# Reordered end of the pipeline: the last tiles' schedule on all engines and the bank used for warm-up matmuls

A Trainium2 kernel in raw Bass, reviewed for correctness before it was run.

## The reference

~~~python
import numpy as np
import jax
import jax.numpy as jnp
def _softmax(x, axis=-1):
    return jax.nn.softmax(x, axis=axis)
def _gelu(x):
    return jax.nn.gelu(x, approximate=True)
def _silu(x):
    return jax.nn.silu(x)
def _sigmoid(x):
    return jax.nn.sigmoid(x)
def _layernorm(x, axis=-1, eps=1e-05):
    m = jnp.mean(x, axis=axis, keepdims=True)
    v = jnp.var(x, axis=axis, keepdims=True)
    return (x - m) / jnp.sqrt(v + eps)
def _scatter_add(tgt, idx, src, axis=0):
    return tgt.at[idx].add(src)
def _segment_sum(src, seg, n):
    return jax.ops.segment_sum(src, seg, n)
kernel_name = 'mk_adj_resnorm_d1_adj_r2_c26ffe'
def setup_inputs(seed: int=0):
    np.random.seed(seed)
    _w = jnp.asarray
    def _rec_inputs():
        import jax
        import jax.numpy as jnp
        _gk = jax.random.key(seed)
        x = 7.22e-05 + 1 * jax.random.normal(jax.random.fold_in(_gk, 1), (128, 64, 512), jnp.float32)
        _a = jax.random.bernoulli(jax.random.fold_in(_gk, 2), 0.125, (128, 64, 64))
        _a = jnp.logical_or(_a, jnp.eye(64, dtype=bool))
        adj = _a.astype(jnp.int32)
        return (x, adj)
    x, adj = _rec_inputs()
    def _L0_gnn_setup():
        import jax, jax.numpy as jnp
        import numpy as np
        import math
        D_MODEL = 512
        N_HEADS = 16
        D_HEAD = D_MODEL // N_HEADS
        B, S = (4, 1024)
        key = jax.random.key(seed)
        ks = jax.random.split(key, 10)
        x = jax.random.normal(ks[0], (B, S, D_MODEL), dtype=jnp.float32)
        mask = jax.random.randint(ks[1], (B, S, S), 0, 2, dtype=jnp.int32)
        eye = jnp.eye(S, dtype=jnp.int32)[None]
        mask = jnp.maximum(mask, eye)
        std = 1.0 / math.sqrt(D_MODEL)
        Wq = jax.random.normal(ks[2], (D_MODEL, D_MODEL), dtype=jnp.float32) * std
        Wk = jax.random.normal(ks[3], (D_MODEL, D_MODEL), dtype=jnp.float32) * std
        Wv = jax.random.normal(ks[4], (D_MODEL, D_MODEL), dtype=jnp.float32) * std
        Wo = jax.random.normal(ks[5], (D_MODEL, D_MODEL), dtype=jnp.float32) * std
        bq = jnp.zeros((D_MODEL,), dtype=jnp.float32)
        bk = jnp.zeros((D_MODEL,), dtype=jnp.float32)
        bv = jnp.zeros((D_MODEL,), dtype=jnp.float32)
        bo = jnp.zeros((D_MODEL,), dtype=jnp.float32)
        return {'x': x, 'mask': mask, 'Wq': Wq, 'bq': bq, 'Wk': Wk, 'bk': bk, 'Wv': Wv, 'bv': bv, 'Wo': Wo, 'bo': bo}
    _L0_gnn_all = _L0_gnn_setup()
    _L0_gnn_in = {k: v for k, v in _L0_gnn_all.items() if k in ('Wq', 'bq', 'Wk', 'bk', 'Wv', 'bv', 'Wo', 'bo')}
    del _L0_gnn_all
    return {'x': x, 'adj': adj, 'L0_gnn_Wq': _L0_gnn_in['Wq'], 'L0_gnn_bq': _L0_gnn_in['bq'], 'L0_gnn_Wk': _L0_gnn_in['Wk'], 'L0_gnn_bk': _L0_gnn_in['bk'], 'L0_gnn_Wv': _L0_gnn_in['Wv'], 'L0_gnn_bv': _L0_gnn_in['bv'], 'L0_gnn_Wo': _L0_gnn_in['Wo'], 'L0_gnn_bo': _L0_gnn_in['bo']}
def reference(x, adj, L0_gnn_Wq, L0_gnn_bq, L0_gnn_Wk, L0_gnn_bk, L0_gnn_Wv, L0_gnn_bv, L0_gnn_Wo, L0_gnn_bo):
    import jax
    import jax.numpy as jnp
    def _L0_gnn_ref(x, mask, Wq, bq, Wk, bk, Wv, bv, Wo, bo):
        import jax, jax.numpy as jnp
        import numpy as np
        import math
        D_MODEL = 512
        N_HEADS = 16
        D_HEAD = D_MODEL // N_HEADS
        B, S = (4, 1024)
        b, s, _ = x.shape
        scale = 1.0 / math.sqrt(D_HEAD)
        def heads(t):
            return t.reshape(b, s, N_HEADS, D_HEAD).transpose(0, 2, 1, 3)
        q = heads(x @ Wq + bq)
        k = heads(x @ Wk + bk)
        v = heads(x @ Wv + bv)
        scores = jnp.einsum('bhqd,bhkd->bhqk', q, k) * scale
        scores = jnp.where(mask[:, None] == 0, -jnp.inf, scores)
        attn = jax.nn.softmax(scores, axis=-1)
        out = jnp.einsum('bhqk,bhkd->bhqd', attn, v)
        out = out.transpose(0, 2, 1, 3).reshape(b, s, D_MODEL)
        return out @ Wo + bo
    x = _layernorm(x + _L0_gnn_ref(x, adj, L0_gnn_Wq, L0_gnn_bq, L0_gnn_Wk, L0_gnn_bk, L0_gnn_Wv, L0_gnn_bv, L0_gnn_Wo, L0_gnn_bo), axis=-1)
    return x
_drawn_inputs = setup_inputs
def setup_inputs(seed=0):
    import zlib
    import numpy as np
    out = dict(_drawn_inputs(seed))
    spreads = {'L0_gnn_bq': (0.0, 0.1),
     'L0_gnn_bk': (0.0, 0.1),
     'L0_gnn_bv': (0.0, 0.1),
     'L0_gnn_bo': (0.0, 0.1)}
    factors = {}
    for name, (base, spread) in spreads.items():
        noise = np.random.default_rng([zlib.crc32(name.encode()), seed]).standard_normal(out[name].shape)
        drawn = base * np.exp(spread * noise) if base else spread * noise
        out[name] = jnp.asarray(drawn.astype(out[name].dtype))
    for name, factor in factors.items():
        out[name] = (out[name] * factor).astype(out[name].dtype)
    return out
~~~

## The kernel before

This version passed the check below.

~~~python
from contextlib import ExitStack
import concourse.bass as bass
from concourse import mybir
F32 = mybir.dt.float32
F32R = mybir.dt.float32r
I32 = mybir.dt.int32
ALU = mybir.AluOpType
ACT = mybir.ActivationFunctionType
AX_X = mybir.AxisListType.X
P = 128
GRAPHS, NODES, D = 128, 64, 512
HEADS = 16
DH = D // HEADS
KC = D // P
HC = P // DH
SQ = 32
TILES = GRAPHS * NODES // P
GT = 4
GROUPS = TILES // GT
SCALE = float(DH) ** -0.5
EPS = 1e-5
MASKED = -3.0e38
DMA = 16
LOOP = 2 * GT
START = [("k", 0), ("q", 2), ("k", 1), ("q", 3), ("k", 2), ("k", 3)]
LAST = TILES - GT
UNITS = {LAST - 4: (0, 1), LAST - 3: (2,), LAST - 2: (3,), LAST - 1: (4, 5), LAST: (6,), LAST + 1: (7,)}
WARM_START, WARM_PT, WARM_OT = 9, 18, 5
def wait_for(eng, sem, count):
    if not isinstance(count, int) or count > 0:
        eng.wait_ge(sem, count)
def attention_kernel(nc, xt_dram, x_dram, adj_dram, w_dram, b_dram, out_dram):
    ctx = ExitStack()
    with ctx:
        def sb(name, shape, dt=F32):
            return ctx.enter_context(nc.sbuf_tensor(name, shape, dt))
        def sem(name):
            return ctx.enter_context(nc.semaphore(name))
        w_hi = [sb(f"w{n}_hi", [P, KC, D], F32R) for n in "qkvo"]
        w_lo = [sb(f"w{n}_lo", [P, KC, D], F32R) for n in "qkvo"]
        x_raw = sb("x_raw", [P, 2, KC, D])
        x_hi = sb("x_hi", [P, 2, KC, D], F32R)
        x_lo = sb("x_lo", [P, 2, KC, D], F32R)
        qt = sb("qt", [P, 2, KC, D])
        kt = sb("kt", [P, 2, KC, D])
        v = sb("v", [P, 2, D])
        row = sb("row", [P, 4, D])
        soft = sb("soft", [P, 2, HEADS * NODES])
        pt = sb("pt", [P, HEADS, NODES])
        ot_hi = sb("ot_hi", [P, KC, P], F32R)
        ot_lo = sb("ot_lo", [P, KC, P], F32R)
        adj = sb("adj", [P, 2, GT, NODES], I32)
        bias = sb("bias", [P, 2, GT, NODES])
        bq = sb("bq", [P, KC])
        bk = sb("bk", [P, KC])
        bv = sb("bv", [P, D])
        bo = sb("bo", [P, D])
        top = sb("top", [P, 2, HEADS])
        total = sb("total", [P, 2, HEADS])
        inverse = sb("inverse", [P, 2, HEADS])
        stats = sb("stats", [P, 2, 6])
        moments = sb("moments", [P, 2, 2])
        shifted = sb("shifted", [P, 2, 1])
        rstd = sb("rstd", [P, 2, 1])
        eps = sb("eps", [P, 1])
        minus_half = sb("minus_half", [P, 1])
        psum_s = ctx.enter_context(nc.psum_tensor("psum_s", [P, 4, D], F32))
        psum_o = ctx.enter_context(nc.psum_tensor("psum_o", [P, 2, D], F32))
        psum_v = ctx.enter_context(nc.psum_tensor("psum_v", [P, D], F32))
        psum_k = ctx.enter_context(nc.psum_tensor("psum_k", [P, D], F32))
        psum_y, psum_q = psum_o[:, 0], psum_o[:, 1]
        wq_in = [sem(f"wq_in{n}") for n in range(KC)]
        wk_in = [sem(f"wk_in{n}") for n in range(KC)]
        x0_in = [sem(f"x0_in{n}") for n in range(KC)]
        w_in = {2: sem("wv_in"), 3: sem("wo_in")}
        b_in = sem("b_in")
        x_in = [sem("x_in0"), sem("x_in1")]
        adj_in = [sem("adj_in0"), sem("adj_in1")]
        row_in = [sem(f"row_in{n}") for n in range(4)]
        stored = [sem(f"stored{n}") for n in range(4)]
        w_hi_done = sem("w_hi_done")
        w_lo_done = sem("w_lo_done")
        const_done, warm_done = sem("const_done"), sem("warm_done")
        x_hi_done = sem("x_hi_done")
        x_lo_done = sem("x_lo_done")
        q_proj, k_proj = sem("q_proj"), sem("k_proj")
        q_done, k_done = sem("q_done"), sem("k_done")
        bias_done = sem("bias_done")
        v_proj, v_done = sem("v_proj"), sem("v_done")
        scored = sem("scored")
        masked = sem("masked")
        topped = sem("topped")
        centred = sem("centred")
        exped = sem("exped")
        summed = sem("summed")
        inverted = sem("inverted")
        normed = sem("normed")
        squares_done = sem("squares_done")
        pt_done = sem("pt_done")
        mixed = sem("mixed")
        ot_hi_done = sem("ot_hi_done")
        ot_lo_done = sem("ot_lo_done")
        y_proj = sem("y_proj")
        row_biased = sem("row_biased")
        row_added = sem("row_added")
        row_stats = sem("row_stats")
        row_moments = sem("row_moments")
        row_shifted = sem("row_shifted")
        row_rstd = sem("row_rstd")
        row_done = sem("row_done")
        pe_went_on, dve_went_on, pool_went_on = sem("pe_went_on"), sem("dve_went_on"), sem("pool_went_on")
        w_raw = [qt[:, 1], kt[:, 1], row[:, :, :], soft[:, :, :].rearrange("p a (c n) -> p (a c) n", n=D)]
        def by_head(ap):
            return ap.rearrange("p (h k) -> p h k", k=NODES)
        def run_slots(eng, slot, peeled):
            for c in range(GT):
                slot(0, c)
            with eng.Fori(0, (GROUPS - 1 - peeled) // 2) as i:
                for c in range(GT, GT + LOOP):
                    slot(i, c)
            for c in range(TILES - peeled * GT, TILES + 2):
                slot(0, c)
        def centre(eng, ops, i, c):
            eng.wait_ge(topped, 8 * i + c + 1)
            ops.tensor_tensor(by_head(soft[:, c % 2, :]), by_head(soft[:, c % 2, :]),
                              top[:, c % 2, :].unsqueeze(2).to_broadcast([P, HEADS, NODES]),
                              ALU.subtract).then_inc(centred, 1)
        def norm(eng, ops, i, c):
            eng.wait_ge(inverted, 8 * i + c + 1)
            ops.tensor_tensor(by_head(soft[:, c % 2, :]), by_head(soft[:, c % 2, :]),
                              inverse[:, c % 2, :].unsqueeze(2).to_broadcast([P, HEADS, NODES]),
                              ALU.mult).then_inc(normed, 1)
        block = ctx.enter_context(nc.Block())
        @block.sync
        def _(sp):
            def load_x(i, c):
                g, buf = 2 * i + c // GT, c // GT % 2
                sp.dma_start(x_raw[:, buf], xt_dram[g]).then_inc(x_in[buf], DMA)
            def load_adj(i, c):
                g, buf = 2 * i + c // GT, c // GT % 2
                sp.dma_start(adj[:, buf], adj_dram[g]).then_inc(adj_in[buf], DMA)
            def load_row(i, c):
                if c >= 4:
                    sp.wait_ge(stored[c % 4], DMA * (2 * i + c // 4))
                sp.dma_start(row[:, c % 4], x_dram[8 * i + c]).then_inc(row_in[c % 4], DMA)
            for kc in range(KC):
                sp.dma_start(w_raw[0][:, kc, :], w_dram[0][:, kc, :]).then_inc(wq_in[kc], DMA)
                sp.dma_start(x_raw[:, 0, kc, :], xt_dram[0, :, kc, :]).then_inc(x0_in[kc], DMA)
            for kc in range(KC):
                sp.dma_start(w_raw[1][:, kc, :], w_dram[1][:, kc, :]).then_inc(wk_in[kc], DMA)
            for dst, src in zip((bq, bk, bv, bo), b_dram):
                sp.dma_start(dst[:, :], src).then_inc(b_in, DMA)
            sp.dma_start(w_raw[2], w_dram[2]).then_inc(w_in[2], DMA)
            load_adj(0, 0)
            load_x(0, GT)
            sp.dma_start(w_raw[3], w_dram[3]).then_inc(w_in[3], DMA)
            sp.wait_ge(x_hi_done, KC)
            sp.wait_ge(x_lo_done, KC)
            load_x(0, 2 * GT)
            sp.wait_ge(w_hi_done, 3 * KC)
            sp.wait_ge(w_lo_done, 3 * KC)
            load_row(0, 0)
            def slot(i, c):
                T = 8 * i + c
                if c % GT == 0 and c < TILES - GT:
                    wait_for(sp, bias_done, 2 * i + c // GT)
                    load_adj(i, c + GT)
                if c % GT == 0 and c < TILES - 3 * GT:
                    sp.wait_ge(x_hi_done, T + 2 * GT)
                    sp.wait_ge(x_lo_done, T + 2 * GT)
                    load_x(i, c + 3 * GT)
                if c < TILES - 1:
                    load_row(i, c + 1)
                if c >= 2:
                    sp.wait_ge(row_done, T - 1)
                    sp.dma_start(out_dram[T - 2], row[:, (c - 2) % 4]).then_inc(stored[(c - 2) % 4], DMA)
            run_slots(sp, slot, 3)
            for n in range(4):
                sp.wait_ge(stored[n], DMA * TILES // 4)
        @block.tensor
        def _(pe):
            def split_matmul(out, kc, left_hi, left_lo, right_hi, right_lo):
                nc.tensor.matmul(out, left_hi, right_hi, start=kc == 0, stop=False)
                nc.tensor.matmul(out, left_hi, right_lo, start=False, stop=False)
                return nc.tensor.matmul(out, left_lo, right_hi, start=False, stop=kc == KC - 1)
            def project_v(i, c, kc):
                T, buf, at = 8 * i + c, c // GT % 2, slice(c % GT * P, (c % GT + 1) * P)
                if kc == 0:
                    if c == 0:
                        pe.wait_ge(k_done, KC)
                        pe.wait_ge(w_hi_done, 3 * KC)
                        pe.wait_ge(w_lo_done, 3 * KC)
                    wait_for(pe, v_done, T)
                last = split_matmul(psum_v[:, :], kc, x_hi[:, buf, kc, at], x_lo[:, buf, kc, at],
                                    w_hi[2][:, kc, :], w_lo[2][:, kc, :])
                if kc == KC - 1:
                    last.then_inc(v_proj, 1)
            def project_q_chunk(i, c, kc, bank):
                buf, m = c // GT % 2, slice(c % GT * P, (c % GT + 1) * P)
                return split_matmul(bank, kc, w_hi[0][:, kc, m], w_lo[0][:, kc, m],
                                    x_hi[:, buf, kc, :], x_lo[:, buf, kc, :])
            def project_q(i, c):
                if c < 2 * GT:
                    pe.wait_ge(q_done, c)
                for kc in range(KC):
                    last = project_q_chunk(i, c, kc, psum_q)
                last.then_inc(q_proj, 1)
            def project_k(i, c, bank=psum_k[:, :]):
                J, buf, m = 8 * i + c, c // GT % 2, slice(c % GT * P, (c % GT + 1) * P)
                if c != 3:
                    wait_for(pe, k_done, J)
                if c % GT == 0 and c > 0:
                    pe.wait_ge(x_hi_done, J + GT)
                    pe.wait_ge(x_lo_done, J + GT)
                for kc in range(KC):
                    if c == 0:
                        pe.wait_ge(w_hi_done, KC + kc + 1)
                        pe.wait_ge(w_lo_done, KC + kc + 1)
                    last = split_matmul(bank, kc, w_hi[1][:, kc, m], w_lo[1][:, kc, m],
                                        x_hi[:, buf, kc, :], x_lo[:, buf, kc, :])
                last.then_inc(k_proj, 1)
            def project_unit(n):
                buf, half, w, proj = LAST // GT % 2, n // 4 * 2 * P, 1 - n % 2, (k_proj, q_proj)[n % 2]
                if n == 0:
                    pe.wait_ge(x_hi_done, TILES)
                    pe.wait_ge(x_lo_done, TILES)
                pe.wait_ge((q_done, k_done)[n % 2], LAST + (n + 1) // 2)
                for m in (n // 2 % 2 * 2, n // 2 % 2 * 2 + 1):
                    for kc in range(KC):
                        last = split_matmul(psum_k[:, m % 2 * 2 * P:(m % 2 + 1) * 2 * P], kc,
                                            w_hi[w][:, kc, m * P:(m + 1) * P], w_lo[w][:, kc, m * P:(m + 1) * P],
                                            x_hi[:, buf, kc, half:half + 2 * P], x_lo[:, buf, kc, half:half + 2 * P])
                last.then_inc(proj, 1)
            def score(i, c, kc):
                T, buf, t = 8 * i + c, c // GT % 2, c % GT
                if t == 0 and c < LAST:
                    pe.wait_ge(q_done, T + kc + 1)
                    pe.wait_ge(k_done, T + kc + 1)
                elif t % 2 == 0 and c >= LAST:
                    pe.wait_ge(q_done, LAST + t + kc // 2 + 1)
                    pe.wait_ge(k_done, LAST + t + kc // 2 + 1)
                if kc == 0:
                    wait_for(pe, masked, T)
                for graph in range(2):
                    rows = slice(t * P + graph * NODES, t * P + (graph + 1) * NODES)
                    for r in range(HC):
                        f = slice(r * DH, (r + 1) * DH)
                        last = nc.tensor.matmul(
                            psum_s[graph * NODES:(graph + 1) * NODES, r, kc * NODES:(kc + 1) * NODES],
                            qt[f, buf, kc, rows], kt[f, buf, kc, rows], start=True, stop=True)
                if kc == KC - 1:
                    last.then_inc(scored, 1)
            def mix(i, c):
                T = 8 * i + c
                pe.wait_ge(pt_done, T + 1)
                pe.wait_ge(v_done, T + 1)
                wait_for(pe, row_added, T)
                if c == 0:
                    pe.wait_ge(q_done, GT + 2)
                elif c < LAST - GT:
                    pe.wait_ge(q_done, T + GT + 1)
                pe.sem_inc(pe_went_on, 1)
                for kc in range(KC):
                    for r in range(HC):
                        h = kc * HC + r
                        for graph in range(2):
                            keys = slice(graph * NODES, (graph + 1) * NODES)
                            last = nc.tensor.matmul(
                                psum_o[r * DH:(r + 1) * DH, graph, kc * NODES:(kc + 1) * NODES],
                                v[keys, c % 2, h * DH:(h + 1) * DH], pt[keys, r * KC + kc, :],
                                start=True, stop=True)
                last.then_inc(mixed, 1)
            def project_out(i, c):
                T = 8 * i + c
                pe.wait_ge(ot_hi_done, T + 1)
                pe.wait_ge(ot_lo_done, T + 1)
                if c == 0:
                    pe.wait_ge(w_hi_done, 4 * KC)
                    pe.wait_ge(w_lo_done, 4 * KC)
                for kc in range(KC):
                    last = split_matmul(psum_y, kc, ot_hi[:, kc, :], ot_lo[:, kc, :],
                                        w_hi[3][:, kc, :], w_lo[3][:, kc, :])
                last.then_inc(y_proj, 1)
            def slot(i, c):
                if c < TILES:
                    score(i, c, 0)
                    score(i, c, 1)
                    score(i, c, 2)
                    project_v(i, c, 0)
                    project_v(i, c, 1)
                    score(i, c, 3)
                if c == 1:
                    project_q(0, 1 + GT)
                elif 2 <= c <= TILES:
                    if c == TILES:
                        pe.wait_ge(v_done, TILES)
                        keep_warm(WARM_PT)
                    mix(i, c - 1)
                if c < TILES:
                    project_v(i, c, 2)
                    project_v(i, c, 3)
                if c == 1:
                    mix(0, 0)
                if c < LAST - GT:
                    project_k(i, c + GT)
                elif len(UNITS.get(c, ())) > 1:
                    project_unit(UNITS[c][0])
                elif c == TILES:
                    keep_warm(WARM_OT)
                if 1 <= c <= TILES:
                    project_out(i, c - 1)
                if c < LAST - GT and c != 1:
                    project_q(i, c + GT)
                elif c in UNITS:
                    project_unit(UNITS[c][-1])
            def keep_warm(count):
                for _ in range(count):
                    nc.tensor.matmul(psum_v[:, :], w_hi[3][:, 0, 0:P], w_hi[3][:, 0, :], start=True, stop=True)
            pe.wait_ge(warm_done, 1)
            keep_warm(WARM_START)
            for kc in range(KC):
                pe.wait_ge(w_hi_done, kc + 1)
                pe.wait_ge(w_lo_done, kc + 1)
                pe.wait_ge(x_hi_done, kc + 1)
                pe.wait_ge(x_lo_done, kc + 1)
                first = project_q_chunk(0, 0, kc, psum_q)
                second = project_q_chunk(0, 1, kc, psum_y)
            first.then_inc(q_proj, 1)
            second.then_inc(q_proj, 1)
            for project, c in START:
                if project == "q":
                    project_q(0, c)
                elif c < 3:
                    project_k(0, c)
                else:
                    project_k(0, c, psum_v[:, :])
            run_slots(pe, slot, 3)
        @block.scalar
        def _(act):
            def split_x(i, c):
                buf, t = c // GT % 2, c % GT
                if t == 0:
                    act.wait_ge(x_in[buf], DMA * (i + c // GT // 2 + (1 if buf else 0)))
                    if c >= 2 * GT:
                        act.wait_ge(q_proj, 8 * i + c - GT)
                if c >= 2 * GT:
                    act.wait_ge(v_proj, 8 * i + c - 2 * GT + 1)
                rows = slice(t * P, (t + 1) * P)
                nc.scalar.copy(x_hi[:, buf, :, rows], x_raw[:, buf, :, rows]).then_inc(x_hi_done, 1)
            def read_q(i, c, bank=psum_q):
                J, buf, m = 8 * i + c, c // GT % 2, c % GT
                act.wait_ge(q_proj, J + 1)
                if c >= 2 * GT:
                    act.wait_ge(scored, J - m - GT)
                nc.scalar.activation(qt[:, buf, m, :], bank, ACT.Identity,
                                     bias=bq[:, m:m + 1], scale=1.0).then_inc(q_done, 1)
            def read_k(i, c, bank=psum_k[:, :]):
                J, buf, m = 8 * i + c, c // GT % 2, c % GT
                act.wait_ge(k_proj, J + 1)
                if c >= 2 * GT:
                    act.wait_ge(scored, J - m - GT)
                nc.scalar.activation(kt[:, buf, m, :], bank, ACT.Identity,
                                     bias=bk[:, m:m + 1], scale=1.0).then_inc(k_done, 1)
            def read_unit(n):
                buf, half = LAST // GT % 2, n // 4 * 2 * P
                to, b, proj, done = ((kt, bk, k_proj, k_done), (qt, bq, q_proj, q_done))[n % 2]
                act.wait_ge(proj, LAST + n // 2 + 1)
                act.wait_ge(scored, LAST - GT)
                for m in (n // 2 % 2 * 2, n // 2 % 2 * 2 + 1):
                    last = nc.scalar.activation(
                        to[:, buf, m, half:half + 2 * P], psum_k[:, m % 2 * 2 * P:(m % 2 + 1) * 2 * P],
                        ACT.Identity, bias=b[:, m:m + 1], scale=1.0)
                last.then_inc(done, 1)
            def exp(i, c):
                T = 8 * i + c
                act.wait_ge(centred, T + 1)
                nc.scalar.activation(soft[:, c % 2, :], soft[:, c % 2, :], ACT.Exp,
                                     scale=SCALE).then_inc(exped, 1)
            def read_ot(i, c):
                T = 8 * i + c
                act.wait_ge(mixed, T + 1)
                wait_for(act, y_proj, T)
                nc.scalar.copy(ot_hi[:, :, :].rearrange("p c (b q) -> p b c q", b=2),
                               psum_o[:, :, 0:KC * NODES].rearrange("p b (c q) -> p b c q", q=NODES)
                               ).then_inc(ot_hi_done, 1)
            def slot(i, c):
                if c == 1:
                    read_q(0, 1 + GT)
                if 1 <= c <= TILES:
                    read_ot(i, c - 1)
                if c < TILES - 2 * GT:
                    split_x(i, c + 2 * GT)
                if c < TILES:
                    exp(i, c)
                if c < LAST - GT:
                    read_k(i, c + GT)
                    if c != 1:
                        read_q(i, c + GT)
                elif c in UNITS:
                    for n in UNITS[c]:
                        read_unit(n)
            def split_w(n, kc):
                if n == 0:
                    act.wait_ge(wq_in[kc], DMA)
                elif n == 1:
                    act.wait_ge(wk_in[kc], DMA)
                elif kc == 0:
                    act.wait_ge(w_in[n], DMA)
                nc.scalar.copy(w_hi[n][:, kc, :], w_raw[n][:, kc, :]).then_inc(w_hi_done, 1)
            for kc in range(KC):
                split_w(0, kc)
                act.wait_ge(x0_in[kc], DMA)
                nc.scalar.copy(x_hi[:, 0, kc, :], x_raw[:, 0, kc, :]).then_inc(x_hi_done, 1)
            for kc in range(KC):
                split_w(1, kc)
            act.wait_ge(b_in, DMA * 4)
            read_q(0, 0)
            read_q(0, 1, psum_y)
            for n, (project, c) in enumerate(START):
                if project == "q":
                    read_q(0, c)
                elif c < 3:
                    read_k(0, c)
                else:
                    read_k(0, c, psum_v[:, :])
                for part in (n % 2 * 2, n % 2 * 2 + 1):
                    if n < 2:
                        split_w(2, part)
                    elif n < 4:
                        split_x(0, GT + part)
                    else:
                        split_w(3, part)
            run_slots(act, slot, 3)
        @block.vector
        def _(dve):
            def split_x(i, c):
                buf, rows = c // GT % 2, slice(c % GT * P, (c % GT + 1) * P)
                dve.wait_ge(x_hi_done, 8 * i + c + 1)
                nc.vector.tensor_tensor(x_lo[:, buf, :, rows], x_raw[:, buf, :, rows],
                                        x_hi[:, buf, :, rows].bitcast(F32), ALU.subtract).then_inc(x_lo_done, 1)
            def read_v(i, c):
                T = 8 * i + c
                dve.wait_ge(v_proj, T + 1)
                wait_for(dve, mixed, T - 1)
                nc.vector.tensor_tensor(v[:, c % 2, :], psum_v[:, :], bv[:, :], ALU.add).then_inc(v_done, 1)
            def mask(i, c):
                T = 8 * i + c
                if c % GT == 0:
                    dve.wait_ge(bias_done, 2 * i + c // GT + 1)
                dve.wait_ge(scored, T + 1)
                wait_for(dve, pt_done, T - 1)
                nc.vector.tensor_tensor(
                    soft[:, c % 2, :].rearrange("p (r c k) -> p r c k", r=HC, k=NODES),
                    psum_s[:, :, 0:KC * NODES].rearrange("p r (c k) -> p r c k", k=NODES),
                    bias[:, c // GT % 2, c % GT, :].unsqueeze(1).unsqueeze(1).to_broadcast([P, HC, KC, NODES]),
                    ALU.add).then_inc(masked, 1)
                dve.wait_ge(masked, T + 1)
                nc.vector.tensor_reduce(top[:, c % 2, :], by_head(soft[:, c % 2, :]), AX_X,
                                        ALU.max).then_inc(topped, 1)
            def transpose(i, c):
                T = 8 * i + c
                dve.wait_ge(normed, T + 1)
                wait_for(dve, mixed, T)
                nc.vector.transpose(pt[:, :, :].rearrange("p h q -> p (h q)"),
                                    soft[:, c % 2, :]).then_inc(squares_done, 1)
                dve.wait_ge(squares_done, T + 1)
                for q0 in range(0, P, SQ):
                    half = q0 // SQ % 2
                    k0 = q0 + SQ * (1 - 2 * half)
                    keys = slice((1 - half) * SQ, (2 - half) * SQ)
                    queries = slice(half * SQ, (half + 1) * SQ)
                    last = nc.vector.transpose(pt[k0:k0 + SQ, :, queries],
                                               by_head(soft[q0:q0 + SQ, c % 2, :])[:, :, keys])
                last.then_inc(pt_done, 1)
            def sum_up(i, c):
                T = 8 * i + c
                dve.wait_ge(exped, T + 1)
                nc.vector.tensor_reduce(total[:, c % 2, :], by_head(soft[:, c % 2, :]), AX_X,
                                        ALU.add).then_inc(summed, 1)
                dve.wait_ge(summed, T + 1)
                nc.vector.reciprocal(inverse[:, c % 2, :], total[:, c % 2, :]).then_inc(inverted, 1)
            def split_ot(i, c):
                T = 8 * i + c
                dve.wait_ge(ot_hi_done, T + 1)
                wait_for(dve, y_proj, T)
                nc.vector.tensor_tensor(
                    ot_lo[:, :, :].rearrange("p c (b q) -> p b c q", b=2),
                    psum_o[:, :, 0:KC * NODES].rearrange("p b (c q) -> p b c q", q=NODES),
                    ot_hi[:, :, :].rearrange("p c (b q) -> p b c q", b=2).bitcast(F32),
                    ALU.subtract).then_inc(ot_lo_done, 1)
            def add_row(i, c):
                T = 8 * i + c
                dve.wait_ge(y_proj, T + 1)
                dve.wait_ge(row_biased, T + 1)
                nc.vector.tensor_tensor(row[:, c % 4, :], psum_y, row[:, c % 4, :],
                                        ALU.add).then_inc(row_added, 1)
                dve.wait_ge(row_added, T + 1)
                nc.vector.bn_stats(stats[:, c % 2, :], row[:, c % 4, :]).then_inc(row_stats, 1)
                dve.wait_ge(row_stats, T + 1)
                dve.sem_inc(dve_went_on, 1)
                nc.vector.bn_aggr(moments[:, c % 2, :], stats[:, c % 2, :]).then_inc(row_moments, 1)
            def norm_row(i, c):
                T = 8 * i + c
                dve.wait_ge(row_rstd, T + 1)
                nc.vector.tensor_scalar(row[:, c % 4, :], row[:, c % 4, :], moments[:, c % 2, 0:1],
                                        rstd[:, c % 2, :], ALU.subtract, ALU.mult).then_inc(row_done, 1)
            def slot(i, c):
                if c < TILES:
                    mask(i, c)
                if c == TILES - 1:
                    centre(dve, nc.vector, i, c)
                if 1 <= c <= TILES:
                    split_ot(i, c - 1)
                if c < TILES:
                    read_v(i, c)
                if c >= 2:
                    norm_row(i, c - 2)
                if c < TILES - 2 * GT:
                    split_x(i, c + 2 * GT)
                if c < TILES:
                    sum_up(i, c)
                if c == TILES - 1:
                    norm(dve, nc.vector, i, c)
                if c == TILES - 1:
                    transpose(i, c)
                if 1 <= c <= TILES:
                    add_row(i, c - 1)
                if c < TILES - 1:
                    transpose(i, c)
            def split_w(n, kc):
                dve.wait_ge(w_hi_done, n * KC + kc + 1)
                nc.vector.tensor_tensor(w_lo[n][:, kc, :], w_raw[n][:, kc, :],
                                        w_hi[n][:, kc, :].bitcast(F32), ALU.subtract).then_inc(w_lo_done, 1)
            nc.vector.memset(w_hi[3][:, 0, :].bitcast(F32), 0.0).then_inc(warm_done, 1)
            for kc in range(KC):
                split_w(0, kc)
                dve.wait_ge(x_hi_done, kc + 1)
                nc.vector.tensor_tensor(x_lo[:, 0, kc, :], x_raw[:, 0, kc, :],
                                        x_hi[:, 0, kc, :].bitcast(F32), ALU.subtract).then_inc(x_lo_done, 1)
            for n in (1, 2):
                for kc in range(KC):
                    split_w(n, kc)
            dve.wait_ge(b_in, DMA * 4)
            for c in range(GT, 2 * GT):
                split_x(0, c)
            for kc in range(KC):
                split_w(3, kc)
            dve.wait_ge(w_lo_done, 4 * KC)
            run_slots(dve, slot, 3)
        @block.gpsimd
        def _(pool):
            def make_bias(i, c):
                g, buf = 2 * i + c // GT, c // GT % 2
                pool.wait_ge(adj_in[buf], DMA * (i + c // GT // 2 + 1))
                if c >= 2 * GT:
                    pool.wait_ge(masked, 4 * g - GT)
                pool.sem_inc(pool_went_on, 1)
                nc.gpsimd.tensor_scalar(bias[:, buf], adj[:, buf], 0.0, MASKED, ALU.is_equal,
                                        ALU.mult).then_inc(bias_done, 1)
            def add_bo(i, c):
                T = 8 * i + c
                pool.wait_ge(row_in[c % 4], DMA * (2 * i + c // 4 + 1))
                nc.gpsimd.tensor_tensor(row[:, c % 4, :], row[:, c % 4, :], bo[:, :],
                                        ALU.add).then_inc(row_biased, 1)
            def make_rstd(i, c):
                T = 8 * i + c
                pool.wait_ge(row_moments, T + 1)
                nc.gpsimd.tensor_tensor(shifted[:, c % 2, :], moments[:, c % 2, 1:2], eps[:, :],
                                        ALU.add).then_inc(row_shifted, 1)
                pool.wait_ge(row_shifted, T + 1)
                nc.gpsimd.tensor_tensor(rstd[:, c % 2, :], shifted[:, c % 2, :], minus_half[:, :],
                                        ALU.pow).then_inc(row_rstd, 1)
            def slot(i, c):
                if c < TILES - 1:
                    centre(pool, nc.gpsimd, i, c)
                if c % GT == 1 and c < TILES - GT:
                    make_bias(i, c + GT)
                if c < TILES - 1:
                    norm(pool, nc.gpsimd, i, c)
                if 1 <= c <= TILES:
                    make_rstd(i, c - 1)
                if c < TILES:
                    add_bo(i, c)
            nc.gpsimd.memset(eps[:, :], EPS)
            nc.gpsimd.memset(minus_half[:, :], -0.5).then_inc(const_done, 1)
            pool.wait_ge(const_done, 1)
            make_bias(0, 0)
            pool.wait_ge(b_in, DMA * 4)
            run_slots(pool, slot, 1)
_SHAPES = {"xt": (GROUPS, P, KC, D), "x": (TILES, P, D), "adj": (GROUPS, P, GT, NODES)}
def kernel(x, adj, L0_gnn_Wq, L0_gnn_bq, L0_gnn_Wk, L0_gnn_bk, L0_gnn_Wv, L0_gnn_bv, L0_gnn_Wo, L0_gnn_bo):
    import numpy as np
    import concourse.bacc as bacc
    from concourse.bass_utils import run_bass_kernel_spmd
    x, adj = np.asarray(x), np.asarray(adj)
    rows = x.reshape(TILES, P, D)
    arrays = {
        "xt": np.ascontiguousarray(x.reshape(GROUPS, GT * P, KC, P).transpose(0, 3, 2, 1)),
        "x": np.ascontiguousarray(rows),
        "adj": np.ascontiguousarray(adj.reshape(GROUPS, GT, P, NODES).transpose(0, 2, 1, 3)),
    }
    for name, w in zip("qkvo", (L0_gnn_Wq, L0_gnn_Wk, L0_gnn_Wv, L0_gnn_Wo)):
        arrays["w" + name] = np.ascontiguousarray(np.asarray(w).reshape(KC, P, D).transpose(1, 0, 2))
    for name, b in zip("qkvo", (L0_gnn_bq, L0_gnn_bk, L0_gnn_bv, L0_gnn_bo)):
        b = np.asarray(b)
        arrays["b" + name] = np.ascontiguousarray(b.reshape(KC, P).T if name in "qk" else b.reshape(1, D))
    arrays = {f"in_{n}": a for n, a in arrays.items()}
    nc = bacc.Bacc("TRN2", target_bir_lowering=False, num_devices=1)
    dram = {n: nc.dram_tensor(n, a.shape, mybir.dt.from_np(a.dtype), kind="ExternalInput").ap()
            for n, a in arrays.items()}
    out = nc.dram_tensor("out_rows", (TILES, P, D), F32, kind="ExternalOutput").ap()
    by_feature = [dram[f"in_b{n}"] for n in "qk"]
    on_all_rows = [dram[f"in_b{n}"].to_broadcast([P, D]) for n in "vo"]
    attention_kernel(nc, dram["in_xt"], dram["in_x"], dram["in_adj"], [dram[f"in_w{n}"] for n in "qkvo"],
                     by_feature + on_all_rows, out)
    result = run_bass_kernel_spmd(nc, [arrays], core_ids=[0])
    return result.results[0]["out_rows"].reshape(GRAPHS, NODES, D)
~~~

## The change

The change shortens the tail of the software pipeline, where the last tile's softmax chain is the critical path. In the slot of tile 63 the Vector engine masks first, then fits the transpose of tile 62 into the time Pool and Scalar need to centre and exponentiate tile 63. The Scalar engine runs that exponential ahead of its attention-output copy, and Pool now centres every tile. The tensor engine finishes the last V projection before `mix` of tile 62 and fills its waits with dummy matmuls, which now go to `psum_k`, idle by then.

~~~diff
--- before.py
+++ after.py
@@ -119,13 +119,8 @@
                 for c in range(GT, GT + LOOP):
                     slot(i, c)
             for c in range(TILES - peeled * GT, TILES + 2):
                 slot(0, c)
-        def centre(eng, ops, i, c):
-            eng.wait_ge(topped, 8 * i + c + 1)
-            ops.tensor_tensor(by_head(soft[:, c % 2, :]), by_head(soft[:, c % 2, :]),
-                              top[:, c % 2, :].unsqueeze(2).to_broadcast([P, HEADS, NODES]),
-                              ALU.subtract).then_inc(centred, 1)
         def norm(eng, ops, i, c):
             eng.wait_ge(inverted, 8 * i + c + 1)
             ops.tensor_tensor(by_head(soft[:, c % 2, :]), by_head(soft[:, c % 2, :]),
                               inverse[:, c % 2, :].unsqueeze(2).to_broadcast([P, HEADS, NODES]),
@@ -290,23 +285,24 @@
                     project_v(i, c, 1)
                     score(i, c, 3)
                 if c == 1:
                     project_q(0, 1 + GT)
-                elif 2 <= c <= TILES:
-                    if c == TILES:
-                        pe.wait_ge(v_done, TILES)
-                        keep_warm(WARM_PT)
+                elif 2 <= c <= TILES and c != TILES - 1:
                     mix(i, c - 1)
                 if c < TILES:
                     project_v(i, c, 2)
                     project_v(i, c, 3)
                 if c == 1:
                     mix(0, 0)
+                elif c == TILES - 1:
+                    pe.wait_ge(q_done, TILES)
+                    keep_warm(WARM_PT)
+                    mix(0, c - 1)
                 if c < LAST - GT:
                     project_k(i, c + GT)
                 elif len(UNITS.get(c, ())) > 1:
                     project_unit(UNITS[c][0])
-                elif c == TILES:
+                elif c >= TILES - 1:
                     keep_warm(WARM_OT)
                 if 1 <= c <= TILES:
                     project_out(i, c - 1)
                 if c < LAST - GT and c != 1:
@@ -314,9 +310,9 @@
                 elif c in UNITS:
                     project_unit(UNITS[c][-1])
             def keep_warm(count):
                 for _ in range(count):
-                    nc.tensor.matmul(psum_v[:, :], w_hi[3][:, 0, 0:P], w_hi[3][:, 0, :], start=True, stop=True)
+                    nc.tensor.matmul(psum_k[:, :], w_hi[3][:, 0, 0:P], w_hi[3][:, 0, :], start=True, stop=True)
             pe.wait_ge(warm_done, 1)
             keep_warm(WARM_START)
             for kc in range(KC):
                 pe.wait_ge(w_hi_done, kc + 1)
@@ -385,13 +381,15 @@
                                ).then_inc(ot_hi_done, 1)
             def slot(i, c):
                 if c == 1:
                     read_q(0, 1 + GT)
+                if c == TILES - 1:
+                    exp(0, c)
                 if 1 <= c <= TILES:
                     read_ot(i, c - 1)
                 if c < TILES - 2 * GT:
                     split_x(i, c + 2 * GT)
-                if c < TILES:
+                if c < TILES - 1:
                     exp(i, c)
                 if c < LAST - GT:
                     read_k(i, c + GT)
                     if c != 1:
@@ -504,12 +502,21 @@
                 dve.wait_ge(row_rstd, T + 1)
                 nc.vector.tensor_scalar(row[:, c % 4, :], row[:, c % 4, :], moments[:, c % 2, 0:1],
                                         rstd[:, c % 2, :], ALU.subtract, ALU.mult).then_inc(row_done, 1)
             def slot(i, c):
+                if c == TILES - 1:
+                    mask(0, c)
+                    transpose(0, c - 1)
+                    sum_up(0, c)
+                    norm(dve, nc.vector, 0, c)
+                    read_v(0, c)
+                    split_ot(0, c - 1)
+                    transpose(0, c)
+                    norm_row(0, c - 2)
+                    add_row(0, c - 1)
+                    return
                 if c < TILES:
                     mask(i, c)
-                if c == TILES - 1:
-                    centre(dve, nc.vector, i, c)
                 if 1 <= c <= TILES:
                     split_ot(i, c - 1)
                 if c < TILES:
                     read_v(i, c)
@@ -518,15 +525,11 @@
                 if c < TILES - 2 * GT:
                     split_x(i, c + 2 * GT)
                 if c < TILES:
                     sum_up(i, c)
-                if c == TILES - 1:
-                    norm(dve, nc.vector, i, c)
-                if c == TILES - 1:
-                    transpose(i, c)
                 if 1 <= c <= TILES:
                     add_row(i, c - 1)
-                if c < TILES - 1:
+                if c < TILES - 2:
                     transpose(i, c)
             def split_w(n, kc):
                 dve.wait_ge(w_hi_done, n * KC + kc + 1)
                 nc.vector.tensor_tensor(w_lo[n][:, kc, :], w_raw[n][:, kc, :],
@@ -561,8 +564,13 @@
                 T = 8 * i + c
                 pool.wait_ge(row_in[c % 4], DMA * (2 * i + c // 4 + 1))
                 nc.gpsimd.tensor_tensor(row[:, c % 4, :], row[:, c % 4, :], bo[:, :],
                                         ALU.add).then_inc(row_biased, 1)
+            def centre(i, c):
+                pool.wait_ge(topped, 8 * i + c + 1)
+                nc.gpsimd.tensor_tensor(by_head(soft[:, c % 2, :]), by_head(soft[:, c % 2, :]),
+                                        top[:, c % 2, :].unsqueeze(2).to_broadcast([P, HEADS, NODES]),
+                                        ALU.subtract).then_inc(centred, 1)
             def make_rstd(i, c):
                 T = 8 * i + c
                 pool.wait_ge(row_moments, T + 1)
                 nc.gpsimd.tensor_tensor(shifted[:, c % 2, :], moments[:, c % 2, 1:2], eps[:, :],
@@ -570,10 +578,10 @@
                 pool.wait_ge(row_shifted, T + 1)
                 nc.gpsimd.tensor_tensor(rstd[:, c % 2, :], shifted[:, c % 2, :], minus_half[:, :],
                                         ALU.pow).then_inc(row_rstd, 1)
             def slot(i, c):
-                if c < TILES - 1:
-                    centre(pool, nc.gpsimd, i, c)
+                if c < TILES:
+                    centre(i, c)
                 if c % GT == 1 and c < TILES - GT:
                     make_bias(i, c + GT)
                 if c < TILES - 1:
                     norm(pool, nc.gpsimd, i, c)
~~~

## The check

The check is the build for the chip, then a run in the instruction-level simulator with its race detector on. The run must end, and the outputs must be finite and agree with the reference within bounds. The ways it can end:

A. it passes
B. a data race: two accesses to the same memory (SBUF, PSUM or DRAM) that nothing orders, a PSUM bank conflict among them
C. a semaphore race: a wait that different increments can meet, or an increment or clear that is not ordered with a wait and can change what the wait sees
D. deadlock or hang: instructions wait on each other for ever, whether the build finds the cycle, the simulator stops, or the run times out
E. NaN or inf turns up in an output or on the way
F. wrong values: finite, but they differ from the reference by more than the check allows
G. a read of memory that was never written or still holds another tile's data, or an access out of bounds
H. the build refuses the kernel: no space, an operand or instruction that the hardware rules do not allow, or a check of the builder such as low-precision accumulation
I. the chip stops the program with an error

## The review, before the run

Constants: TILES = 64, LAST = 60. Every edited branch that depends on the last tiles lies in the peeled part, where `i` is 0. For PE, ACT, DVE and SP that part covers c = 52..65; for Pool it covers 60..65.

**Warm-up bank.** `keep_warm` now writes `psum_k[:, :]`.
- At the start nothing has used that bank. `project_k(0, 0)` follows on the same engine with `start=kc == 0`, and the first reader waits on `k_proj`.
- At the end the last reader of `psum_k` is `read_unit(7)` in ACT slot 61. `q_done` receives 60 increments from `read_q` (0..59) and four from units 1, 3, 5, 7. So `pe.wait_ge(q_done, TILES)` is reachable and covers that read. `read_unit(6)` is earlier on the same engine.
- `elif c >= TILES - 1` also fires at c = 65, giving five extra matmuls after the last projection. Nothing reads their bank, so this is waste only.
- `psum_v` has no PE write after `project_v(63)`, so `read_v(63)` is undisturbed.

**Deadlock, slot 63.**
- PE: `score(63)` needs masked ≥ 63, and `project_v(63)` needs v_done ≥ 63. Both come from DVE slot 62.
- DVE: `mask(63)` needs scored ≥ 64 and pt_done ≥ 62. `transpose(61)` still runs in slot 61 because 61 < 62.
- `transpose(62)` needs normed ≥ 63. Pool slot 62 supplies it after `sum_up(62)`. It also needs mixed ≥ 62, from PE slot 62.
- `sum_up(63)` needs exped ≥ 64. The chain is Pool `centre(63)` on topped ≥ 64, then ACT `exp(0, c)`, now ahead of `read_ot(62)`. After `norm(62)` and before that centre Pool needs from others only row_moments ≥ 62, from DVE slot 62, and `row_in`.
- `read_v(63)` needs v_proj ≥ 64. PE issues all of `project_v(63)` before blocking in `mix(0, c - 1)`.
- `mix(62)` needs pt_done ≥ 63, v_done ≥ 63 and row_added ≥ 62, all earlier on DVE than `split_ot(62)`, which waits for its result through `read_ot(62)`.
- `add_row(62)` needs y_proj ≥ 63, from `project_out(62)`. `mix(63)` then needs row_added ≥ 63. No cycle.

**Counts.** Tiles 62 and 63 are each transposed once, both in slot 63. `exp(63)` is issued once, since the old call is guarded by `c < TILES - 1`. After the `return`, slots 64 and 65 still run `norm_row(62)`, `norm_row(63)`, `split_ot(63)` and `add_row(63)`. `centred` now has one incrementing engine. `normed` has two, but DVE waits for 63 before its own increment makes 64.

**Buffers.**
- `soft`: `mask(63)` writes half 1, last read by `transpose(61)`, ordered by `wait_for(dve, pt_done, T - 1)`. Half 0 stays intact for the delayed `transpose(62)`, since no tile 64 exists.
- `pt` has a single buffer. `transpose(63)` waits mixed ≥ 63, so `mix(62)` has read it. `mix(63)` waits pt_done ≥ 64.
- `v`: `read_v(63)` overwrites half 1 after mixed ≥ 62.
- `psum_o`: `mix(62)` follows row_added ≥ 62 and the ot waits of `project_out(61)`. `project_out(62)` waits for both readers.
- `moments` and `rstd`: `norm_row(61)` still precedes the `add_row(63)` that overwrites half 1. `row` keeps its four-deep order.
- The Trainium skill's VectorE page warns that the engine's drain does not protect a same-engine read after a write. The new order keeps waits on `masked`, `summed`, `inverted`, `normed`, `row_added` and `row_stats` at such pairs, and the wait on `squares_done` between the transposes that write `pt`.

**Numerics and shapes.** The operands and arithmetic are unchanged. Tile 63 is centred on Pool instead of DVE, using the form already used for the other tiles. `centre` is defined inside the Pool function before its use.

The place deserving least trust is the DVE list in slot 63, because it delays `transpose(62)` beyond `mask(63)`. The waits above close it.

Chances: A 94%, B 2%, C 1%, D 1%, E 0.5%, F 0.5%, G 0.5%, H 0.5%, I 0%.
Forecast: A

## The result

The version passed the check.

## Which parts matter

Each of these was run through the same check:

- the change without its part at lines 123 to 127 (from `def centre(eng, ops, i, c):`) of the kernel before: passed the check
- the change without its part at lines 294 to 304 (from `elif 2 <= c <= TILES:`) of the kernel before: passed the check
- the change without its part at lines 308 to 318 (from `elif c == TILES:`) of the kernel before: failed with a data race ("PsumBankConflict: PSUM bank conflict (core 0): DVE READ(psum_v) and the earlier PE WRITE(psum_v) both use PSUM bank 6, partitions 0-31, and nothing orders them: the earlier instruction is PE instruction #7203 and engine DVE is only synchronized with PE instructions through #7185. Two engines may not access one 2048-byte PSUM bank within the same 32-partition quadrant at the same time, reads included and whether or not their bytes overlap (here partitions 0-127 on PE and 0-127 on DVE): the bank is one single-ported RAM per partition and the hardware does ")

## Why

**Warm-up bank.** The dummy matmuls moved from `psum_v` to `psum_k`, and this move is load-bearing. In the PE list for slot 63, `keep_warm(WARM_PT)` comes straight after `project_v(i, c, 3)`, behind `pe.wait_ge(q_done, TILES)`. That wait says nothing about DVE having read `psum_v`. `read_v(0, c)` for tile 63 sits fifth in DVE's new list, behind `transpose(0, c - 1)`, `sum_up` and `norm`.

With the dummy matmuls still on `psum_v`, PE writes the bank while DVE may read it. The run without lines 308 to 318 kept that bank and failed with "DVE READ(psum_v) and the earlier PE WRITE(psum_v)". The gap between the PE instructions in that message, #7185 and #7203, is 18, the value of `WARM_PT`. This fits the slot-63 burst, though the message names no trip. The version before was safe because it waited `pe.wait_ge(v_done, TILES)` first.

That left-out part also holds the `elif c >= TILES - 1` guard, but putting the old guard back only removes dummy matmuls. The bank change is therefore what matters.

**Who frees `psum_k`.** The last reader is `read_unit(7)`, in ACT slot 61. `q_done` gets 60 increments from `read_q` and 4 from odd units, so 64 covers that read.

The explicit wait in slot 63 is not the only cover. For tile 62, t is 2, and `pe.wait_ge(q_done, LAST + t + kc // 2 + 1)` gives 60 + 2 + 1 + 1 = 64 at kc = 2. PE has passed this before slot 63.

The run without lines 294 to 304 lost the explicit wait, still issued `keep_warm(WARM_OT)` on `psum_k` in slot 63, and passed. It also put `mix(62)` back between the second and third chunk of `project_v(63)`, so the new position of `mix(62)` is not needed for correctness.

**DVE order in slot 63.** `transpose(0, c - 1)` precedes `split_ot(0, c - 1)`. This matters because `split_ot(62)` waits for `read_ot(62)`, which waits for `mix(62)`, which waits `pe.wait_ge(pt_done, T + 1)` from `transpose(62)`. With the two swapped, DVE would wait for its own later instruction: a deadlock by the code, not run.

**One transpose per tile.** `if c < TILES - 2:` leaves tiles 62 and 63 to the new list. With the old guard, tile 62 would be transposed twice. The second pass could overwrite `pt` while `mix(62)` reads it, and `pt_done` would run one ahead (not run).

**Buffers.**
- `mask(63)` writes half 1 of `soft`. `wait_for(dve, pt_done, T - 1)` requires 62, so `transpose(61)` has read that half.
- The delayed `transpose(62)` reads half 0, which no later tile overwrites.
- `transpose(63)` reuses `pt` behind `wait_for(dve, mixed, T)`, that is 63, so `mix(62)` is done.

**Semaphores.** `centred` is now raised by Pool alone. `normed` is raised by Pool up to 63 and once by DVE, after DVE's `transpose(62)` has waited for 63.

**Shared `centre`.** The run that kept the old helper passed. Pool's local definition hides it.

**What is not settled.** No run left out the DVE list, the earlier `exp(0, c)` or the Pool change. These rest on the code and on the pass of the whole version. No timing is shown, so whether the tail became shorter is open.

## On a chip

Nothing shown ran on a chip, so the effect of the dummy matmuls on the tensor engine's clock and the length of the tail are unmeasured. The Trainium skill's "TensorE: Matmul & The Clock Gate" says the clock depends on activity in a free-running window, so the benefit may vary from run to run.

## The review in hindsight

The forecast was right. The deciding step was counting waits around the moved warm-up matmuls: the review found that the last reader of `psum_k` is `read_unit(7)`, that `q_done` reaches 64 after it, and that with the new bank "`psum_v` has no PE write after `project_v(63)`, so `read_v(63)` is undisturbed." That last sentence names the property whose loss made the run without lines 308 to 318 fail.

Two points can be added, neither an error in the review. It names only `pe.wait_ge(q_done, TILES)` as freeing `psum_k`, which is correct. `score` for tile 62 already waits for `q_done` 64 at kc = 2, and the run without the explicit wait passed.

It also gave the least trust to the DVE list in slot 63. Every run shown contains that list and none leaves it out, so its separate effect is not shown. The only one that broke did so at the warm-up bank, which the review treated as one check among several.

## What to carry to other kernels

When filler matmuls move earlier in a schedule, check the bank they write against its last reader at the new point: the wait that made the old place safe may not come with them. Here a wait on one semaphore freed `psum_k` but said nothing about `psum_v`, and keeping the old bank was a race. Before calling a wait necessary, look for an earlier wait on the same engine and the same semaphore that already reaches the same count.
